# A change to a kernel

A Trainium2 kernel in raw Bass. Each change is traced through the code before it is run; then its result is given, and at the end why.

## The inputs

The reference program's inputs, by name, type and shape:

~~~text
L0_attn_x: float32 [16, 512, 256]
L0_attn_w_qkv: float32 [768, 256]
L0_attn_b_qkv: float32 [768]
L0_attn_w_proj: float32 [256, 256]
L0_attn_b_proj: float32 [256]
L0_attn_pos_independent: float32 [64, 2]
L0_ffn_kernel: bfloat16 [256, 256]
L0_ffn_input_scale: float32 [1]
L0_ffn_kernel_scale: float32 [1]
L0_ffn_bias: bfloat16 [256]
~~~

## The kernel

This version passes the check below. Parts that the changes do not touch are left out, as marked.

~~~python
import itertools
from contextlib import ExitStack
import numpy as np
import concourse.bass as bass
from concourse import mybir
P = 128
B, T, C = 16, 512, 256
H, HD = 16, 16
TT = T // P
CT = C // P
G = 4
HU = H // G
BASE = 2500
EPS = 1e-5
PAIRS = H // 2
ROWS = 4
SLOTS = 12
CHUNKS = 12
ROW = G * SLOTS
WJ = [T - P * j for j in range(TT)]
LAST_SLOT = [3, 7, 11]
QUERY_TILES = [(3,)] * 4 + [(2,)] * 4 + [(1, 0)] * 4
PV_AT = [(1, 0), (2, 3), (3, 3), (0, 0)]
PV_REST_AT = {0: (1, 3), 3: (0, 3)}
MT_AT, FIRST_MT_AT = [(0, 3), (1, 3), (2, 3), (3, 3)], (0, 2)
QK_AT = [(0, 6), (0, 9), (1, 6), (1, 9)]
V_AT = [(2, 6), (2, 9)]
FF_AT = [(2, 0), (2, 0)]
PJ_AT = [(3, 0), (3, 6)]
T_AT = (3, 9)
OUT_AT = 4
FIRST_MT_OUT_AT = (0, 3)
MAX_AT, FIRST_MAX_AT = 2, (0, 1)
QK_HI_AT, QK_LO_AT = [(0, 6), (0, 9), (1, 6), (1, 9)], [(0, 7), (0, 10), (1, 7), (1, 10)]
V_OUT_AT = [(2, 6), (2, 9)]
AH_AT = [(2, 2), (2, 3)]
FF_OUT_AT = [(2, 0), (2, 1)]
RESULT_AT = [(3, 0), (3, 6)]
NORM_AT = [(3, 1), (3, 3), (3, 4), (3, 6)]
XH_AT = [(3, 9), (3, 10)]
XL_AT = [(3, 9), (0, 2)]
INVERT_AT, LAST_INVERT_AT = (0, 8), (2, 11)
LATE_INVERT_AT, LATE_AH_AT = (1, 1), [(2, 4), (2, 5)]
LAST_DENOMINATORS_AT, LAST_INVERSES_AT = (3, 7), (3, 9)
STATS_AT, AGGR_AT = [(0, 6), (0, 6), (1, 3), (1, 3)], (1, 6)
MAGIC_AT, FIRST_MAGIC_AT = [(2, 1), (2, 2), (2, 3)], [(0, 1), (0, 3), (0, 4)]
FIRST_CHUNKS = [0, 1, 4, 5, 8, 9, 2, 3, 6, 7, 10, 11]
KINDS = ("PV", "MT", "QK", "V", "FF", "PJ", "T")
ORDER = [(KINDS[kind], i) for _, kind, i in sorted((at, kind, i) for kind, ats in enumerate(
    (PV_AT, MT_AT, QK_AT, V_AT, FF_AT, PJ_AT, [T_AT, T_AT])) for i, at in enumerate(ats))]
assert len(ORDER) % 2 == 0
MISC_BANK = {job: n % 2 for n, job in enumerate(ORDER)}
MISC_BANK["V", 0], MISC_BANK["V", 1] = MISC_BANK["V", 1], MISC_BANK["V", 0]
MASKED = -1.0e30
LEAST = -3.0e38
Q_HI, K_HI = slice(0, 2), slice(0, 3, 2)
Q_LO, K_LO = 2, 1
E4_LEAST = 2.0 ** -6
E4_MAGIC = 1.5 * 2.0 ** 20
E4_OVER = float(np.finfo(np.float32).max / np.float32(464.0))
F32 = mybir.dt.float32
F32R = mybir.dt.float32r
BF16 = mybir.dt.bfloat16
I32 = mybir.dt.int32
ALU = mybir.AluOpType
ACT = mybir.ActivationFunctionType
AX_X = mybir.AxisListType.X
AX_XY = mybir.AxisListType.XY
def due(jobs, g, k, lag=0):
    return [i for i, (jg, jk) in enumerate(jobs) if SLOTS * jg + jk == SLOTS * g + k - lag]
def position_tables():
    dim = C // 2
    freqs = (1.0 / BASE ** (np.arange(dim, dtype=np.float64) / dim))[: dim - C // 4].astype(np.float32)
    angle = np.arange(T, dtype=np.float64)[None, :] * freqs.astype(np.float64)[:, None]
    c, s = np.cos(angle).reshape(8, 8, T), np.sin(angle).reshape(8, 8, T)
    q = np.concatenate([c, s], axis=1).reshape(P, T)
    k = np.concatenate([c - s, c + s], axis=1).reshape(P, T)
    return [a.reshape(4, 32, T).swapaxes(0, 1).reshape(P, T).astype(np.float32) for a in (q, k)]
def build(nc, x, w_qkv, b_qkv, w_proj, b_proj, pos, ffn_w, s_in, s_k, ffn_b, feat_q, feat_k, out):
    with ExitStack() as ctx:
        def sb(name, shape, dt):
            return ctx.enter_context(nc.sbuf_tensor(name, shape, dt))
        def ps(name, shape):
            return ctx.enter_context(nc.psum_tensor(name, shape, F32))
        def sem(name):
            return ctx.enter_context(nc.semaphore(name))
        STK = sb("stacks", [P, PAIRS, 2, T], F32R)
        EXT = sb("low_features", [P, PAIRS // 2, 2, T], F32R)
        PROBS = sb("probs", [P, HU * (T + sum(WJ))], F32)
        X = sb("x_ring", [P, 4, TT, C], F32)
        XN = sb("xn", [P, TT, C], F32)
        XH = sb("xnT_hi", [P, CT, T], F32R)
        XL = sb("xnT_lo", [P, CT, T], F32R)
        QKP = sb("qk_parts", [P, 2, ROWS, 2, T], F32R)
        VA = sb("v_ones", [P, TT, H, HD, 2], F32)
        VS = sb("v_rows", [P, TT, C], F32)
        OT = sb("out_T", [P, T], F32)
        AS = sb("attn", [P, 2, CT, T], F32)
        DEN = sb("denominators", [P, T // 8], F32)
        RT = sb("last_inverses_T", [P, 2, TT * HU], F32)
        RTX = sb("last_inverses_T_wide", [P, 2, TT * HU, HD], F32)
        RDEN = sb("denominators_inv", [P, T // 8], F32)
        AH = sb("attn_hi", [P, CT, T], F32R)
        AL = sb("attn_lo", [P, CT, T], F32R)
        XB = sb("xnT_bf16", [P, CT, T], BF16)
        QZ = sb("quant_work", [P, 2, CT, T], F32)
        QT, QM = QZ[:, 0], QZ[:, 1]
        QE = XN[:, :, :].rearrange("p t c -> p (t c)").rearrange("p (a n) -> p a n", n=T)
        XQ = sb("xq", [P, CT, T], BF16)
        Y1 = XB[:, :, :].rearrange("p a n -> p (a n)").rearrange("p (t c) -> p t c", c=C)
        MX = sb("row_max", [P, 2, HU * 2 * TT], F32)
        MH = sb("row_max_hi", [P, 2, HU * 2 * TT], F32R)
        SGN = sb("part_sign", [HU * 2 * TT, 2], F32)
        MTS = sb("neg_max_T", [HU * 2 * TT, 2, P], F32R)
        ST6 = sb("bn_six", [P, TT, 6], F32)
        MV = sb("mean_var", [P, TT, 2], F32)
        VE = sb("var_eps", [P, TT], F32)
        RSTD = sb("rstd", [P, TT], F32)
        NH = sb("neg_half", [P, TT], F32)
        NM = sb("neg_mean", [P, TT], F32)
        NMR = sb("neg_mean_rstd", [P, TT], F32)
        WH = sb("w_qkvT_hi", [P, CT, 3 * C], F32R)
        WL = sb("w_qkvT_lo", [P, CT, 3 * C], F32R)
        PH = sb("w_projT_hi", [P, CT, C], F32R)
        PL = sb("w_projT_lo", [P, CT, C], F32R)
        KQ = sb("ffn_w_q", [P, CT, C], BF16)
        IDF = sb("ident_f32", [P, P], F32)
        NID = sb("neg_ident", [P, P], F32R)
        CMQ = sb("causal_mask_q", [P, T], BF16)
        BQ = sb("b_qkv", [P, 6], F32)
        BP = sb("b_proj", [P, C], F32)
        BF = sb("b_ffn", [P, C], BF16)
        SC = sb("ffn_scales", [P, 5], F32)
        POS = sb("pos_col", [P, 1], F32)
        HEAD = sb("same_head", [P, P], F32)
        ROWC = sb("rows_of_head", [P, 4], F32)
        CSUM = sb("const_bias", [P, 2], F32)
        CPART = sb("const_bias_parts", [P, 5, 2], F32)
        CLO = sb("const_bias_hi", [P, 2], F32R)
        RB = QE
# ... lines 141 to 148 left out
        SB_ = [ps(f"score_{i}", [P, 512]) for i in "abc"]
        STB = [ps(f"scoreT_{i}", [P, 512]) for i in "abc"]
        MBS = [ps("misc_a", [P, 512]), ps("misc_b", [P, 512])]
        w_loaded = sem("qk_weights_loaded")
        wv_loaded = sem("v_weights_loaded")
        bq_loaded = sem("qk_bias_loaded")
        bq_scaled = sem("q_bias_scaled")
        bp_ready = sem("v_bias_projected")
        bp_made = sem("biases_added")
        first_pair = sem("first_pair_loaded")
        sign_step = sem("part_sign_steps")
        rows_made = sem("head_rows_made")
        head_made = sem("same_head_steps")
        csum_ready = sem("const_bias_in_psum")
        csum_copied = sem("const_bias_copied")
        cpart_step = sem("const_bias_steps")
        const_made = sem("const_rows_made")
        small_loaded = sem("small_inputs_loaded")
        consts_made = sem("constants_made")
        ident_steps = sem("identity_steps")
        feat_raw = sem("features_loaded_raw")
        setup_T = sem("setup_transposed")
        setup_hi = sem("setup_hi_written")
        setup_lo = sem("setup_lo_written")
        setup_step = sem("setup_vector_steps")
        feat_hi = sem("feature_hi_written")
        feat_parts = sem("feature_parts_made")
        feat_loaded = [sem(f"low_features{g}_loaded") for g in range(2)]
        kq_step = sem("ffn_weight_steps")
        kq_made = sem("ffn_weights_quantised")
        x_loaded = sem("x_loaded")
        bn_done = sem("bn_stats_done")
        mv_done = sem("mean_var_done")
        ve_done = sem("var_eps_done")
        nm_done = sem("neg_mean_done")
        rstd_done = sem("rstd_done")
        nmr_done = sem("neg_mean_rstd_done")
        xn_ready = sem("xn_ready")
        t_ready = sem("xnT_in_psum")
        xb_ready = sem("xnT_bf16_written")
        xh_ready = sem("xnT_hi_written")
        xl_ready = sem("xnT_lo_written")
        qk_ready = sem("qk_in_psum")
        qh_ready = sem("qk_hi_written")
        qc_ready = sem("first_qk_hi_copied")
        ql_ready = sem("qk_lo_written")
        stack_loaded = [sem(f"stack{g}_loaded") for g in range(G)]
        max_loaded = [sem(f"max{g}_in_stack") for g in range(G)]
        s_ready = sem("scores_in_psum")
        max_done = sem("chunk_max_done")
        mh_done = sem("max_hi_written")
        mt_ready = sem("max_T_in_psum")
        mts_ready = sem("max_T_written")
        st_ready = sem("scoresT_in_psum")
        exp_done = sem("exp_done")
        mask_done = sem("probs_masked")
        pv_done = sem("pv_done")
        ot_ready = sem("out_T_written")
        ot_stored = [sem(f"out_T{i}_regrouped") for i in range(2)]
        den_loaded = [sem(f"denominators{i}_regrouped") for i in range(2)]
        rc_ready = sem("denominators_inverted")
        rc_stored = sem("inverses_stored")
        rb_loaded = sem("inverses_spread")
        lt_ready = sem("last_denominators_transposed")
        li_ready = sem("last_denominators_inverted")
        lw_ready = sem("last_inverses_widened")
        ly_ready = sem("last_inverses_in_psum")
        la_ready = sem("last_heads_in_psum")
        lc_ready = sem("last_heads_copied")
        lp_done = sem("last_first_half_projected")
        div_done = sem("attn_divided")
        ah_ready = sem("attn_hi_written")
        al_ready = sem("attn_lo_written")
        v_ready = sem("v_in_psum")
        vs_ready = sem("v_rows_written")
        va_ready = sem("v_beside_ones")
        qt_done = sem("quant_t_done")
        qz_done = sem("quant_over_done")
        qk_magic = sem("quant_guard_done")
        qe_done = sem("quant_exponent_done")
        qm_done = sem("quant_magic_done")
        qr_done = sem("quant_rounded")
        xq_ready = sem("xq_ready")
        ff_ready = sem("ffn_in_psum")
        y1_ready = sem("y1_written")
        y2_ready = sem("y2_written")
        xp_ready = sem("x_plus_bias")
# ... lines 236 to 239 left out
        def probs(g, j):
            if j == 0:
                o, w, at = HU * T * (g % 2), T, slice(0, T)
            elif j == 1:
                o, w, at = 2 * HU * T, WJ[1], slice(0, WJ[1])
            else:
                o, w, at = 2 * HU * T + HU * WJ[1], WJ[2] + WJ[3], slice(0, WJ[2]) if j == 2 else slice(WJ[2], WJ[2] + WJ[3])
            return PROBS[:, o:o + HU * w].rearrange("p (h n) -> p h n", h=HU)[:, :, at]
        def by_pairs(a):
            return a.rearrange("p (i j) -> p j i", j=4)
        def pair_rows(u):
            return slice(u % 4, P, 4)
        def head_rows(h):
            return slice(64 * (h % 2) + h // 2, 64 * (h % 2) + 64, 4)
        def qk_part(m, part):
            at = ((Q_HI, Q_LO), (K_HI, K_LO))[m % 2][part]
            return QKP[:, m // 2, at, m % 2, :]
        def misc_of(kind, i):
            return MBS[MISC_BANK[kind, i]]
        def probs_slot(g, k):
            if k < 8:
                return probs(g, k // 4)[:, k % 4, :]
            o = 2 * HU * T + HU * WJ[1] + (WJ[2] + WJ[3]) * (k % 4)
            return PROBS[:, o:o + WJ[2] + WJ[3]]
        def rows_of(h):
            return slice(64 * (h % 2), 64 * (h % 2) + 64), h // 2
        def max_rows(g, h):
            o, u = 64 * (h % 2), (HU * g + h) // 2
            if g < 2:
                return EXT[o + 32:o + 34, u, 0, :].bitcast(F32)
            return STK[o + 11:o + 16:4, u, 0, :].bitcast(F32)
        def send_max(eng, g, heads=range(HU)):
            for h in heads:
                eng.dma_start(max_rows(g, h), MTS[2 * TT * h:2 * TT * h + 2 * TT, g % 2, :].bitcast(F32)) \
                    .then_inc(max_loaded[g], 16)
        def wait_alone(eng, always, *pairs):
            held = [(s, v if isinstance(v, int) else eng.compute_val(v)) for s, v in pairs]
            eng.wait_ge(*always)
            for s, v in held:
                eng.wait_ge(s, v)
        def send_attn(eng, b, g):
            r = 64 * (g % 2)
            eng.dma_start(attn_row(b)[r:r + HU * HD, g // 2, :], OT[0:P:2, :]).then_inc(ot_stored[g % 2], 16)
            eng.dma_start(DEN[32 * g:32 * g + 32, :], OT[1:P:2 * HD, :]).then_inc(den_loaded[g % 2], 16)
        def store_last(eng, t):
            eng.wait_ge(out_ready, 2 * B + t + 1)
            eng.dma_start(out[B - 1:B, P * t:P * t + P, :].rearrange("o p c -> p (o c)"), x_slot(B - 1)[:, t, :]) \
                .then_inc(out_stored, 16)
        recips = nc.dram_tensor("recips", (H, T), F32, kind="Internal").ap()
        def attn_row(b):
            return AS[:, bass.ds(b % 2, 1), :, :].rearrange("p o a n -> p (o a) n")
        def x_slot(b):
            return X[:, bass.ds(b % 4, 1), :, :].rearrange("p o t c -> p (o t) c")
        block = ctx.enter_context(nc.Block())
        @block.sync
        def _(sp):
            def load_x(b):
                sp.dma_start(x_slot(b), x[bass.ds(b, 1), :, :].rearrange("o (t p) c -> p (o t) c", p=P)) \
                    .then_inc(x_loaded, 16)
            def load_stack(b, g):
                for u in (2 * g, 2 * g + 1):
                    sp.dma_start(STK[:, u, :, :].bitcast(F32), QKP[pair_rows(u), u // 4, :, :, :].bitcast(F32)) \
                        .then_inc(stack_loaded[g], 16)
            def load_max(b, g):
                sp.wait_ge(mts_ready, 4 * b + g + 1)
                send_max(sp, g)
            def regroup(b, g, early):
                if g == 0 and not early:
                    wait_alone(sp, (w_loaded, 16), (al_ready, b), (rc_ready, b), (ot_ready, 4 * b + g + 1))
                else:
                    sp.wait_ge(ot_ready, 4 * b + g + 1)
                send_attn(sp, b, g)
            def store_recips(b):
                wait_alone(sp, (w_loaded, 16), (rc_ready, b + 1), (rb_loaded, 32 * (b + 1)))
                sp.dma_start(recips.rearrange("h (e j) -> (h e) j", e=8), RDEN[:, :]).then_inc(rc_stored, 16)
            def spread_recips(b, last):
                if not last:
                    wait_alone(sp, (w_loaded, 16), (rc_stored, 16 * (b + 1)), (t_ready, 2 * (b + 3)))
                else:
                    sp.wait_ge(rc_stored, 16 * (b + 1))
                    sp.wait_ge(qm_done, 2 * B)
                for ct in range(CT):
                    src = recips[8 * ct:8 * ct + 8, :].unsqueeze(1).broadcast_to([8, HD, T])
                    sp.dma_start(RB[:, ct, :], src).then_inc(rb_loaded, 16)
            def first_heads_recips():
                sp.wait_ge(rc_ready, B)
                sp.wait_ge(rb_loaded, 32 * B)
                sp.dma_start(recips[0:8, :].rearrange("h (e j) -> (h e) j", e=8), RDEN[0:64, :]).then_inc(rc_stored, 16)
                sp.wait_ge(rc_stored, 16 * B)
                sp.wait_ge(div_done, B - 1)
                sp.dma_start(RB[:, 0, :], recips[0:8, :].unsqueeze(1).broadcast_to([8, HD, T])).then_inc(rb_loaded, 16)
            sp.sem_inc(out_stored, 16)
            sp.sem_inc(rb_loaded, 32)
            sp.sem_inc(stack_loaded[0], 16)
            load_x(0)
            sp.dma_start(w_raw[:, 0:4, :], w_qkv[0:2 * C, :].rearrange("(m p) c -> p m c", p=P)).then_inc(w_loaded, 16)
            sp.dma_start(w_raw[:, 4:6, :], w_qkv[2 * C:3 * C, :].rearrange("(m p) c -> p m c", p=P)) \
                .then_inc(wv_loaded, 16)
            sp.dma_start(BQ[:, 4:6], b_qkv[2 * C:3 * C].rearrange("(m p) -> p m", p=P),
                         allow_slow_non_contiguous=True).then_inc(small_loaded, 16)
            sp.dma_start(SC[:, 0:1], s_in.partition_broadcast(P)).then_inc(small_loaded, 16)
# ... lines 341 to 347 left out
            def load_low_features(g):
                for h in range(HU * g, HU * g + HU):
                    o = 64 * (h % 2)
                    sp.dma_start(EXT[o:o + 32, h // 2, :, :].bitcast(F32),
                                 ext_raw[head_rows(h), :, :, :].bitcast(F32)).then_inc(feat_loaded[g], 16)
            sp.wait_ge(feat_parts, 1)
            sp.wait_ge(consts_made, 3)
            load_low_features(0)
            sp.wait_ge(ql_ready, 2)
            sp.wait_ge(qc_ready, 2)
            for u, loaded in enumerate((first_pair, stack_loaded[0])):
                sp.dma_start(STK[:, u, :, :].bitcast(F32), QKP[pair_rows(u), 0, :, :, :].bitcast(F32)).then_inc(loaded, 16)
            load_stack(0, 1)
            sp.wait_ge(ql_ready, 4)
            sp.wait_ge(qc_ready, 4)
            sp.wait_ge(const_made, 2)
            load_low_features(1)
            sp.wait_ge(mts_ready, 1)
            send_max(sp, 0, (0, 1))
            load_stack(0, 2)
            def store_out(b):
                sp.wait_ge(out_ready, 2 * (b + 1))
                sp.dma_start(out[bass.ds(b - 1, 1), :, :].rearrange("o (t p) c -> p (o t) c", p=P),
                             x_slot(b + 3)).then_inc(out_stored, 16)
            def body(b, first, last, load):
                if not first:
                    sp.wait_ge(st_ready, ROW * b)
                load_stack(b, 3)
                if load:
                    if not first:
                        sp.wait_ge(out_stored, 16 * b)
                    sp.wait_ge(x_loaded, 16 * (b + 2))
                    load_x(b + 2)
                if last:
                    load_max(b, 1)
                if not first:
                    regroup(b - 1, 3, False)
                if not last:
                    load_max(b, 1)
                if not first:
                    store_recips(b - 1)
                if not last:
                    wait_alone(sp, (w_loaded, 16), (st_ready, ROW * b + SLOTS),
                               (ql_ready, 4 * (b + 1) + 2))
                    load_stack(b + 1, 0)
                if not first:
                    spread_recips(b - 1, last)
                load_max(b, 2)
                regroup(b, 0, first)
                if not last:
                    wait_alone(sp, (w_loaded, 16), (st_ready, ROW * b + 2 * SLOTS))
                    load_stack(b + 1, 1)
                load_max(b, 3)
                regroup(b, 1, first)
                if last:
                    first_heads_recips()
                if not last:
                    wait_alone(sp, (w_loaded, 16), (st_ready, ROW * b + 3 * SLOTS),
                               (ql_ready, 4 * (b + 1) + 4))
                    load_stack(b + 1, 2)
                if not last:
                    load_max(b + 1, 0)
                regroup(b, 2, first)
                if not first and not last:
                    store_out(b)
            body(0, True, False, True)
            with sp.Fori(1, B - 2) as b:
                body(b, False, False, True)
            body(B - 2, False, False, False)
            body(B - 1, False, True, False)
            store_out(B - 1)
            for t in (0, 2):
                store_last(sp, t)
            sp.wait_ge(out_stored, 16 * (B + 4))
        @block.tensor
        def _(pe):
            mm = nc.tensor.matmul
            bank_read = [None, None]
            def done(kind, i, b):
                return {"V": (vs_ready, 2 * b + i + 3), "T": (xl_ready, 2 * b + i + 5),
                        "QK": (ql_ready, 4 * b + i + 5), "FF": (y1_ready, 2 * b + i + 1),
                        "PV": (ot_ready, 4 * b + (i + 1) % G), "PJ": (out_ready, 2 * b + i + 1), "MT": (mts_ready, 4 * b + i + 2)}[kind]
            def misc(kind, i, b):
                n = MISC_BANK[kind, i]
                if bank_read[n]:
                    pe.wait_ge(*bank_read[n])
                bank_read[n] = done(kind, i, b)
                return MBS[n]
            def split3(o, a, b_, n):
                (ah, al), (bh, bl) = a, b_
                for ct in range(CT):
                    for i, (l, r) in enumerate(((ah, bh), (ah, bl), (al, bh))):
                        last = mm(o, l(ct), r(ct), start=(ct == 0 and i == 0), stop=(ct == CT - 1 and i == 2))
                return last
            def job_T(b, ct):
                if ct == 0:
                    pe.wait_ge(xn_ready, TT * (b + 1))
                bank = misc("T", ct, b - 2)
                for t in range(TT):
                    last = nc.tensor.transpose(bank[:, P * t:P * t + P], XN[:, t, P * ct:P * ct + P], IDF[:, :])
                last.then_inc(t_ready, 1)
            def job_QK(b, m):
                col = P * [0, 2, 1, 3][m]
                if m == 0:
                    pe.wait_ge(xl_ready, 2 * (b + 1))
                bank = misc("QK", m, b - 1)
                split3(bank[:, :], (lambda ct: WH[:, ct, col:col + P], lambda ct: WL[:, ct, col:col + P]),
                       (lambda ct: XH[:, ct, :], lambda ct: XL[:, ct, :]), T).then_inc(qk_ready, 1)
            def by_tokens(bank, i, ah, al, bh, bl):
                for t in (2 * i, 2 * i + 1):
                    o = bank[:, C * (t % 2):C * (t % 2) + C]
                    last = split3(o, (lambda ct: ah[:, ct, P * t:P * t + P], lambda ct: al[:, ct, P * t:P * t + P]),
                                  (bh, bl), C)
                return last
            def job_V(b, i):
                by_tokens(misc("V", i, b - 1), i, XH, XL, lambda ct: WH[:, ct, 2 * C:3 * C], lambda ct: WL[:, ct, 2 * C:3 * C]) \
                    .then_inc(v_ready, 1)
            def job_PJ(b, i):
                if i == 0:
                    pe.wait_ge(al_ready, b + 2)
                by_tokens(misc("PJ", i, b + 1), i, AH, AL, lambda ct: PH[:, ct, :], lambda ct: PL[:, ct, :]).then_inc(pj_ready, 1)
            def job_FF(b, i):
                if i == 0:
                    pe.wait_ge(xq_ready, b + 1)
                    pe.wait_ge(kq_made, 1)
                bank = misc("FF", i, b)
                for t in (2 * i, 2 * i + 1):
                    for ct in range(CT):
                        last = mm(bank[:, C * (t % 2):C * (t % 2) + C], XQ[:, ct, P * t:P * t + P], KQ[:, ct, :],
                                  start=(ct == 0), stop=(ct == CT - 1))
                last.then_inc(ff_ready, 1)
            def job_MT(b, g):
                pe.wait_ge(mh_done, 4 * b + g + 1)
                bank = misc("MT", (g - 1) % G, b if g else b - 1)
                mm(bank[0:HU * 2 * TT, 0:P], MX[:, g % 2, :], IDF[:, :], start=True, stop=False, is_transpose=True)
                mm(bank[0:HU * 2 * TT, 0:P], MH[:, g % 2, :], NID[:, :], start=False, stop=True).then_inc(mt_ready, 1)
            def scores(b, g, c, n=None):
                early = n is not None
                n = CHUNKS * g + c if n is None else n
                rows, u = rows_of(HU * g + (c % 4 ^ 1))
                if c == 0 and not early:
                    pe.wait_ge(stack_loaded[g], 32 * (b + 1))
                if n >= 3 or not early:
                    pe.wait_ge(max_done, ROW * b + n - 2)
                o = 0
                for qt in QUERY_TILES[c]:
                    w = P * (qt + 1)
                    last = mm(SB_[n % 3][:, o:o + w], STK[rows, u, 0, P * qt:P * qt + P], STK[rows, u, 1, 0:w],
                              start=True, stop=True)
                    o += w
                    if qt == QUERY_TILES[c][-1]:
                        last.then_inc(s_ready, 1)
                    yield
            def scores_T(b, g, k, first):
                n = SLOTS * g + k
                rows, u = rows_of(HU * g + k % 4)
                if k == 0:
                    if isinstance(b, int) and b == 0 and g < 2:
                        pe.wait_ge(feat_loaded[g], 64)
                    pe.wait_ge(max_loaded[g], 64 * (b + 1))
                if n >= 3 or not first:
                    pe.wait_ge(exp_done, ROW * b + n - 2)
                tiles = [k // 4] if k < 8 else [2, 3]
                o = 0
                for j in tiles:
                    bank = STB[n % 3][:, o:o + WJ[j]]
                    o += WJ[j]
                    last = mm(bank, STK[rows, u, 1, P * j:P * j + P], STK[rows, u, 0, P * j:T], start=True, stop=(g >= 2))
                    if g < 2:
# ... lines 517 to 522 left out
            def in_turn(*streams):
                streams = list(streams)
                while streams:
                    streams = [x for x in streams if next(x, streams) is not streams]
            def pv(b, g, tiles, then):
# ... lines 528 to 531 left out
                elif then and g < 3:
                    job_MT(*then)
                bank = misc_of("PV", g)
                for j in tiles:
                    pe.wait_ge(mask_done, 12 * b + 3 * g + min(j, 2) + 1)
# ... lines 537 to 547 left out
            def warm(n, bank):
                for _ in range(n):
                    mm(bank[:, :], CMQ[:, 0:P], CMQ[:, :], start=True, stop=True)
            pe.wait_ge(ident_steps, 5)
            warm(8, SB_[0])
            pe.wait_ge(w_loaded, 16)
            for ct in range(CT):
                for m in range(4):
# ... lines 556 to 566 left out
            pe.wait_ge(feat_raw, 48)
            mm(STB[1][:, 0:2], HEAD[:, :], POS[:, 0:1].broadcast_to([P, 2]), start=True, stop=True).then_inc(csum_ready, 1)
            warm(8, STB[2])
            pe.wait_ge(setup_lo, 2)
# ... lines 571 to 584 left out
            def project_bias():
                pe.wait_ge(setup_lo, 4)
                pe.wait_ge(bq_scaled, 1)
                for ct in range(CT):
                    for i, w in enumerate((PH, PL)):
                        last = mm(STB[0][:, 0:C], BQ[:, 4 + ct:5 + ct].broadcast_to([P, P]), w[:, ct, :].bitcast(F32),
                                  start=(ct == 0 and i == 0), stop=(ct == CT - 1 and i == 1))
                last.then_inc(bp_ready, 1)
            def warm_halves(n):
                for _ in range(n):
                    for half, bank in ((slice(0, 64), STB[2]), (slice(64, P), STB[1])):
                        mm(bank[:, :], STK[half, 0, 1, 0:P], STK[half, 0, 0, :], start=True, stop=True)
            job_V(0, 1)
            pe.wait_ge(first_pair, 16)
            for n, c in enumerate(FIRST_CHUNKS):
                if n == CHUNKS // 2:
                    pe.wait_ge(stack_loaded[0], 32)
# ... lines 602 to 626 left out
            def last_denominators(g):
                pe.wait_ge(ot_ready, 4 * (B - 1) + g + 1)
                for t in range(TT):
                    o = HU * (TT * (g - 2) + t)
                    last = mm(SB_[2][:, o:o + HU], OT[:, P * t:P * t + P], IDF[:, 1:P:2 * HD], start=True, stop=True)
                last.then_inc(lt_ready, 1)
            def last_inverses(g):
                r = 64 * (g % 2)
                pe.wait_ge(lw_ready, g - 1)
                for t in range(TT):
                    last = mm(SB_[0][r:r + 64, P * t:P * t + P], RTX[:, g - 2, HU * t:HU * t + HU, :].rearrange("p h d -> p (h d)"),
                              IDF[:, :], start=True, stop=True)
                last.then_inc(ly_ready, 1)
            def body(b, first, last, more):
                if not first and not last:
                    for n in range(2):
                        job = [x for x in ORDER if MISC_BANK[x] == n][-1]
                        bank_read[n] = done(*job, b - 1)
                for g in range(G):
                    nb, ng = (b, g + 2) if g < 2 else (b + 1, g - 2)
                    ahead = not (last and g >= 2)
                    for k in range(SLOTS):
                        pb, pg = (b, g - 1) if g else (b - 1, 3)
                        if ahead:
                            in_turn(scores_T(b, g, k, first), scores(nb, ng, k))
                        else:
                            in_turn(scores_T(b, g, k, first))
                        if not (first and g == 0):
                            then = None if last and g in (0, 3) else (b, g + 1) if g < 3 else (b + 1, 0)
                            if (g, k) == PV_AT[pg]:
                                pv(pb, pg, range(1) if pg in PV_REST_AT else range(TT), None if pg in PV_REST_AT else then)
                            if pg in PV_REST_AT and (g, k) == PV_REST_AT[pg]:
                                pv(pb, pg, range(1, TT), then)
                        if (first or last) and (g, k) == FIRST_MT_AT:
                            job_MT(b, 1)
                        if last and (g, k) == LAST_DENOMINATORS_AT:
                            pe.wait_ge(max_done, ROW * B)
                            last_denominators(2)
                        if last and (g, k) == LAST_INVERSES_AT:
                            last_inverses(2)
                        if not last:
                            for i in due(QK_AT, g, k):
                                job_QK(b + 1, i)
                            for i in due(V_AT, g, k):
                                job_V(b + 1, i)
                        for i in due(FF_AT, g, k):
                            job_FF(b, i)
                        if not first:
                            for i in due(PJ_AT, g, k):
                                job_PJ(b - 1, i)
                        if (g, k) == T_AT and more:
                            for i in range(CT):
                                job_T(b + 2, i)
            body(0, True, False, True)
            with pe.Fori(1, B - 2) as b:
                body(b, False, False, True)
            body(B - 2, False, False, False)
            body(B - 1, False, True, False)
            pv(B - 1, 3, range(TT), None)
            banks = STB + [MBS[1 - MISC_BANK["PV", 3]]]
            everything, first_half, last_half = (slice(0, P), 0), (slice(0, 64), 1), (slice(64, P), 1)
            def last_PJ(part, a, w, start=False, stop=False, signal=None):
                rows, ct = part
                for t in range(TT):
                    last = mm(banks[t][:, 0:C], a[rows, ct, P * t:P * t + P], w[rows, ct, :], start=start, stop=stop)
                    if signal is not None:
                        last.then_inc(signal, 1)
            pe.wait_ge(exp_done, ROW * B)
            pe.wait_ge(out_ready, 2 * B)
            pe.wait_ge(ah_ready, 2 * B - 1)
            last_PJ(everything, AH, PH, start=True)
            last_PJ(everything, AH, PL)
            last_denominators(3)
            mm(SB_[1][64:P, :], IDF[:, 0:P:2], OT[:, :], start=True, stop=True).then_inc(la_ready, 1)
            pe.wait_ge(al_ready, B + 1)
            last_PJ(everything, AL, PH)
            last_inverses(3)
            pe.wait_ge(ah_ready, 2 * B)
            last_PJ(first_half, AH, PH)
            last_PJ(first_half, AH, PL)
            pe.wait_ge(al_ready, B + 2)
            last_PJ(first_half, AL, PH, signal=lp_done)
            pe.wait_ge(lp_done, TT)
            pe.wait_ge(ah_ready, 2 * B + 1)
            last_PJ(last_half, AH, PH)
            last_PJ(last_half, AH, PL)
            pe.wait_ge(al_ready, B + 3)
            last_PJ(last_half, AL, PH, stop=True, signal=pj_ready)
        @block.scalar
        def _(act):
            A = nc.scalar.activation
            act.dma_start(fq_raw, feat_q).then_inc(feat_raw, 16)
            act.dma_start(fk_raw, feat_k).then_inc(feat_raw, 16)
            act.dma_start(POS[:, :], pos.rearrange("a b -> (a b)").rearrange("(p o) -> p o", o=1)) \
                .then_inc(feat_raw, 16)
            for m in range(4):
                act.dma_start(BQ[:, m:m + 1], b_qkv[P * m:P * m + P].rearrange("(j i) -> i j", j=4),
                              allow_slow_non_contiguous=True).then_inc(bq_loaded, 16)
            def V_evac(b, i, n=None):
                act.wait_ge(v_ready, 2 * b + (i if n is None else n) + 1)
                if i == 0 and not (isinstance(b, int) and b == 0):
                    act.wait_ge(va_ready, b)
                A(VS[:, 2 * i:2 * i + 2, :], misc_of("V", i)[:, :].rearrange("p (t c) -> p t c", c=C), ACT.Copy).then_inc(vs_ready, 1)
            def XH_evac(b, ct):
                act.wait_ge(t_ready, 2 * b + ct + 1)
                A(XH[:, ct, :], misc_of("T", ct)[:, :], ACT.Copy).then_inc(xh_ready, 1)
            def XB_evac(b, ct):
                A(XB[:, ct, :], misc_of("T", ct)[:, :], ACT.Copy).then_inc(xb_ready, 1)
            def QK_evac(b, m):
                act.wait_ge(qk_ready, 4 * b + m + 1)
                for g in ((0, 1) if m < 2 else (2, 3)):
                    act.wait_ge(stack_loaded[g], 32 * b)
                bias = [0, 2, 1, 3][m]
                A(qk_part(m, 0), misc_of("QK", m)[:, :].unsqueeze(1).broadcast_to([P, 2, T]), ACT.Identity, bias=BQ[:, bias:bias + 1]).then_inc(qh_ready, 1)
            def max_hi(b, g):
                act.wait_ge(max_done, ROW * b + CHUNKS * (g + 1))
                whole = MX[:, g % 2, :].rearrange("p (h i t) -> p h i t", i=2, t=TT)[:, :, 1, :]
                both = MH[:, g % 2, :].rearrange("p (h i t) -> p i h t", i=2, t=TT)
                A(both, whole.unsqueeze(1).broadcast_to([P, 2, HU, TT]), ACT.Copy).then_inc(mh_done, 1)
            def max_T(b, g):
                if isinstance(b, int) and b == 0 and g == 0:
                    act.wait_ge(sign_step, 2)
                act.wait_ge(mt_ready, 4 * b + g + 1)
                A(MTS[:, g % 2, :], misc_of("MT", (g - 1) % G)[0:HU * 2 * TT, 0:P], ACT.Copy, scale=SGN[:, 1:2]) \
                    .then_inc(mts_ready, 1)
            def normalise(b, t):
                if t == 0:
                    act.wait_ge(t_ready, 2 * b)
                    if not (isinstance(b, int) and b == 1):
                        act.wait_ge(qm_done, 2 * b)
                wait_alone(act, (w_loaded, 16), (nmr_done, b + 1))
                A(XN[:, t, :], x_slot(b)[:, t, :], ACT.Identity, scale=RSTD[:, t:t + 1], bias=NMR[:, t:t + 1]) \
                    .then_inc(xn_ready, 1)
            for ct in range(CT):
                act.wait_ge(setup_T, ct + 1)
                A(WH[:, ct, 0:C], SB_[ct][:, 0:C], ACT.Copy, scale=HD ** -0.5)
                A(WH[:, ct, C:2 * C], SB_[ct][:, C:2 * C], ACT.Copy).then_inc(setup_hi, 1)
            act.wait_ge(bq_loaded, 64)
            A(BQ[:, 0:2], BQ[:, 0:2], ACT.Copy, scale=HD ** -0.5).then_inc(bq_scaled, 1)
            act.wait_ge(nmr_done, 1)
            for t in range(TT):
                A(XN[:, t, :], x_slot(0)[:, t, :], ACT.Identity, scale=RSTD[:, t:t + 1], bias=NMR[:, t:t + 1]) \
                    .then_inc(xn_ready, 1)
            for ct in range(CT):
                XH_evac(0, ct)
            act.wait_ge(csum_ready, 1)
            A(CSUM[:, :], STB[1][:, 0:2], ACT.Copy).then_inc(csum_copied, 1)
            for ct in range(CT):
                act.wait_ge(xl_ready, ct + 1)
                XB_evac(0, ct)
            act.wait_ge(bq_scaled, 1)
            def first_QK_evac(m):
                act.wait_ge(qk_ready, m + 1)
                bias = [0, 2, 1, 3][m]
                A(qk_part(m, 0)[:, 0, :], misc_of("QK", m)[:, :], ACT.Identity, bias=BQ[:, bias:bias + 1]).then_inc(qh_ready, 1)
                act.wait_ge(qh_ready, m + 1)
                A(qk_part(m, 0)[:, 1, :], qk_part(m, 0)[:, 0, :].bitcast(F32), ACT.Copy).then_inc(qc_ready, 1)
            for m in (0, 1):
                first_QK_evac(m)
            act.wait_ge(setup_T, 3)
            A(WH[:, :, 2 * C:3 * C], SB_[2][:, :].rearrange("p (a c) -> p a c", c=C), ACT.Copy).then_inc(setup_hi, 1)
            for m in (2, 3):
                first_QK_evac(m)
            for t in range(TT):
                normalise(1, t)
            for n, i in enumerate((1, 0)):
                V_evac(0, i, n)
            max_hi(0, 0)
# ... lines 795 to 797 left out
            act.wait_ge(setup_T, 4)
            A(PH[:, :, :], STB[0][:, :].rearrange("p (a c) -> p a c", c=C), ACT.Copy).then_inc(setup_hi, 1)
            act.wait_ge(qz_done, 1)
            for ct in range(CT):
# ... lines 802 to 804 left out
            def out_T(b, g, skip_wait):
                act.wait_ge(pv_done, 4 * b + g + 1)
                if not skip_wait:
                    before = (g - 1) % 2, 16 * (2 * b + (g + 1) // 2)
                    act.wait_ge(ot_stored[before[0]], before[1])
                    act.wait_ge(den_loaded[before[0]], before[1])
                if g == 3 and isinstance(b, int) and b == B - 1:
                    act.wait_ge(lt_ready, 1)
                A(OT[:, :], misc_of("PV", g)[:, :], ACT.Copy).then_inc(ot_ready, 1)
            def attn_hi(b, ct):
                if ct == 0:
                    act.wait_ge(div_done, b + 1)
                    act.wait_ge(pj_ready, 2 * (b + 1))
                A(AH[:, ct, :], attn_row(b)[:, ct, :], ACT.Copy).then_inc(ah_ready, 1)
            def body(b, first, last, more):
                for g in range(G):
                    for k in range(SLOTS):
# ... lines 822 to 840 left out
                        if not last:
                            for i in due(QK_HI_AT, g, k):
                                QK_evac(b + 1, i)
                            for i in due(V_OUT_AT, g, k):
# ... lines 845 to 856 left out
                        for i in due(FF_OUT_AT, g, k):
                            act.wait_ge(ff_ready, 2 * b + i + 1)
                            if i == 0 and not last:
                                act.wait_ge(qz_done, b + 2)
                            A(Y1[:, 2 * i:2 * i + 2, :], misc_of("FF", i)[:, :].rearrange("p (t c) -> p t c", c=C),
                              ACT.Identity, scale=SC[:, 3:4]).then_inc(y1_ready, 1)
            body(0, True, False, True)
            with act.Fori(1, B - 2) as b:
# ... lines 865 to 868 left out
            def last_hi(n, rows, ct):
                act.wait_ge(div_done, B + n)
                A(AH[rows, ct, :], last_attn[rows, ct, :], ACT.Copy).then_inc(ah_ready, 1)
            act.wait_ge(pj_ready, 2 * B)
            last_hi(0, slice(0, P), 0)
            last_hi(1, slice(0, 64), 1)
            out_T(B - 1, 3, False)
            act.wait_ge(la_ready, 1)
            A(last_attn[64:P, 1, :], SB_[1][64:P, :], ACT.Copy).then_inc(lc_ready, 1)
            last_hi(2, slice(64, P), 1)
            for t in (1, 3):
                store_last(act, t)
        @block.vector
        def _(dve):
            V = nc.vector
            def stats(b, t):
                if t == 0:
                    dve.wait_ge(x_loaded, 16 * (b + 1))
                V.bn_stats(ST6[:, t, :], x_slot(b)[:, t, :]).then_inc(bn_done, 1)
            def aggregate(b):
                if not (isinstance(b, int) and b == 0):
                    dve.wait_ge(ve_done, b)
                    dve.wait_ge(nm_done, b)
                for t in range(TT):
                    wait_alone(dve, (x_loaded, 16), (bn_done, 4 * b + t + 1))
                    V.bn_aggr(MV[:, t, :], ST6[:, t, :]).then_inc(mv_done, 1)
            def T_lo(b, ct):
                if isinstance(b, int) and b == 0:
                    dve.wait_ge(xh_ready, ct + 1)
                else:
                    dve.wait_ge(xb_ready, 2 * b + ct + 1)
                V.tensor_tensor(XL[:, ct, :], misc_of("T", ct)[:, :], XH[:, ct, :].bitcast(F32), ALU.subtract) \
                    .then_inc(xl_ready, 1)
            def QK_lo(b, m):
                bias = [0, 2, 1, 3][m]
                dve.wait_ge(qh_ready, 4 * b + m + 1)
                V.scalar_tensor_tensor(out=qk_part(m, 1), in0=misc_of("QK", m)[:, :], scalar=BQ[:, bias:bias + 1],
                                       in1=qk_part(m, 0)[:, 0, :].bitcast(F32), op0=ALU.add, op1=ALU.subtract) \
                    .then_inc(ql_ready, 1)
            def chunk_max(b, g, c, n=None):
                n, h, o = CHUNKS * g + c if n is None else n, c % 4 ^ 1, 0
                wait_alone(dve, (x_loaded, 16), (s_ready, ROW * b + n + 1))
                for qt in QUERY_TILES[c]:
                    w = P * (qt + 1)
                    bank = SB_[n % 3][:, o:o + w]
                    o += w
                    last = V.tensor_tensor_reduce(bank, bank, CMQ[:, T - w:T], 1.0, LEAST, ALU.add, ALU.max,
                                                  MX[:, g % 2, 8 * h + 4 + qt:8 * h + 5 + qt])
                last.then_inc(max_done, 1)
            def invert(b):
                for i in range(2):
                    dve.wait_ge(den_loaded[i], 32 * (b + 1))
                V.reciprocal(RDEN[:, :], DEN[:, :]).then_inc(rc_ready, 1)
            def result(b, i):
                dve.wait_ge(pj_ready, 2 * b + i + 3)
                dve.wait_ge(xy_ready, b + 1)
                xs = x_slot(b + 4)[:, 2 * i:2 * i + 2, :]
                V.tensor_tensor(xs, misc_of("PJ", i)[:, :].rearrange("p (t c) -> p t c", c=C), xs, ALU.add) \
                    .then_inc(out_ready, 1)
            def quant_magic(b, part):
# ... lines 929 to 942 left out
            def then(ins):
                step[0] += 1
                ins.then_inc(setup_step, 1)
                dve.wait_ge(setup_step, step[0])
# ... lines 947 to 991 left out
            dve.wait_ge(consts_made, 1)
            for n, c in enumerate(FIRST_CHUNKS):
                chunk_max(0, 0, c, n)
            dve.wait_ge(kq_step, 3)
# ... lines 996 to 1010 left out
            def invert_last(g):
                dve.wait_ge(lt_ready, g - 1)
                o = HU * TT * (g - 2)
                V.reciprocal(RT[:, g - 2, :], SB_[2][:, o:o + HU * TT]).then_inc(li_ready, 1)
                dve.wait_ge(li_ready, g - 1)
                V.tensor_copy(RTX[:, g - 2, :, :], RT[:, g - 2, :].unsqueeze(2).broadcast_to([P, TT * HU, HD])).then_inc(lw_ready, 1)
            def body(b, first, last, more):
                for g in range(G):
                    nb, ng = (b, g + 2) if g < 2 else (b + 1, g - 2)
                    ahead = not (last and g >= 2)
                    for k in range(SLOTS):
                        if ahead:
                            chunk_max(nb, ng, k)
                        if not last:
                            for i in due(XL_AT, g, k):
                                if not (first and g == 0) and (g < 3 or more):
                                    T_lo(b + 1 if g < 3 else b + 2, i)
                            for i in due(QK_LO_AT, g, k):
                                QK_lo(b + 1, i)
                        if not first:
# ... lines 1031 to 1057 left out
            def last_lo(n, rows, ct):
                dve.wait_ge(ah_ready, 2 * B - 1 + n)
                V.tensor_tensor(AL[rows, ct, :], at[rows, ct, :], AH[rows, ct, :].bitcast(F32), ALU.subtract).then_inc(al_ready, 1)
# ... lines 1061 to 1080 left out
        def _(pool):
            GP = nc.gpsimd
            def rstd(b):
                if isinstance(b, int) and b == 0:
                    pool.wait_ge(mv_done, 4)
                else:
                    wait_alone(pool, (ident_steps, 3), (mv_done, 4 * b + 4), (nmr_done, b))
                GP.tensor_scalar(VE[:, :], MV[:, :, 1], 1.0, EPS, ALU.mult, ALU.add).then_inc(ve_done, 1)
                pool.wait_ge(ve_done, b + 1)
                GP.tensor_tensor(RSTD[:, :], VE[:, :], NH[:, :], ALU.pow).then_inc(rstd_done, 1)
                GP.tensor_scalar(NM[:, :], MV[:, :, 0], -1.0, 0.0, ALU.mult, ALU.add).then_inc(nm_done, 1)
                pool.wait_ge(nm_done, b + 1)
                pool.wait_ge(rstd_done, b + 1)
                GP.tensor_tensor(NMR[:, :], NM[:, :], RSTD[:, :], ALU.mult).then_inc(nmr_done, 1)
            def quant_scale(b):
                if isinstance(b, int) and b == 0:
                    pool.wait_ge(xb_ready, 2)
                else:
                    wait_alone(pool, (ident_steps, 3), (xb_ready, 2 * (b + 1)), (xq_ready, b))
                GP.tensor_scalar(QT, XB[:, :, :], SC[:, 2:3], 1.0, ALU.mult, ALU.mult).then_inc(qt_done, 1)
                GP.tensor_scalar(QM, XB[:, :, :], SC[:, 2:3], E4_OVER, ALU.mult, ALU.mult).then_inc(qz_done, 1)
                wait_alone(pool, (ident_steps, 3), (qz_done, b + 1))
                GP.tensor_scalar(QM, QM, 0.0, E4_MAGIC, ALU.mult, ALU.add).then_inc(qk_magic, 1)
            def quant_round(b):
                pool.wait_ge(qm_done, 2 * (b + 1))
                GP.tensor_tensor(QT, QT, QM, ALU.add).then_inc(qr_done, 1)
            def quant_write(b):
                pool.wait_ge(qr_done, b + 1)
                pool.wait_ge(ff_ready, 2 * b)
                GP.tensor_tensor(XQ[:, :, :], QT, QM, ALU.subtract).then_inc(xq_ready, 1)
            def mask(b, g, i):
                wait_alone(pool, (ident_steps, 3), (exp_done, ROW * b + SLOTS * g + LAST_SLOT[i] + 1))
                for j in ((0,), (1,), (2, 3))[i]:
                    d = probs(g, j)[:, :, 0:P]
                    last = GP.affine_select(out=d, in_=d, compare_op=ALU.is_ge, fill=0.0, base=0,
                                            pattern=[[0, HU], [1, P]], channel_multiplier=-1)
                last.then_inc(mask_done, 1)
            def ffn_bias(b):
                pool.wait_ge(y1_ready, 2 * (b + 1))
                GP.tensor_tensor(Y1[:, :, :], Y1[:, :, :], BF[:, :].unsqueeze(1).broadcast_to([P, TT, C]),
                                 ALU.add).then_inc(y2_ready, 1)
            def add_ffn(b):
                pool.wait_ge(y2_ready, b + 1)
                pool.wait_ge(xp_ready, b + 1)
                xs = x_slot(b + 4)
                GP.tensor_tensor(xs, xs, Y1[:, :, :], ALU.add).then_inc(xy_ready, 1)
            def add_bias(b):
                pool.wait_ge(xn_ready, TT * (b + 1))
                pool.wait_ge(bp_made, 1)
                xs = x_slot(b)
                GP.tensor_tensor(xs, xs, BP[:, :].unsqueeze(1).broadcast_to([P, TT, C]), ALU.add) \
                    .then_inc(xp_ready, 1)
            def v_beside_ones(b):
                if isinstance(b, int) and b == 0:
                    pool.wait_ge(vs_ready, 2)
                else:
                    wait_alone(pool, (ident_steps, 3), (vs_ready, 2 * (b + 1)), (pv_done, 4 * b))
                GP.tensor_scalar(VA[:, :, :, :, 0].rearrange("p t h d -> p (t h d)"), VS[:, :, :].rearrange("p t c -> p (t c)"),
                                 1.0, 0.0, ALU.mult, ALU.add).then_inc(va_ready, 1)
            def divide(b):
                at = attn_row(b)
                wait_alone(pool, (ident_steps, 3), (rb_loaded, 32 * (b + 2)), (ot_stored[0], 32 * (b + 1)),
                           (ot_stored[1], 32 * (b + 1)))
                GP.tensor_tensor(at, at, RB, ALU.mult).then_inc(div_done, 1)
            def attn_parts(b):
                at = attn_row(b)
                wait_alone(pool, (ident_steps, 3), (ah_ready, 2 * (b + 1)))
                GP.tensor_tensor(AL[:, :, :], at, AH[:, :, :].bitcast(F32), ALU.subtract) \
                    .then_inc(al_ready, 1)
            def const_rows():
                def row(d, n):
                    return ROWC[:, d:d + 1].broadcast_to([P, n])
                q, k = QKP[:, 1, ROWS - 1, 0, :], QKP[:, 1, ROWS - 1, 1, :]
                pool.wait_ge(rows_made, 1)
# ... lines 1155 to 1163 left out
                pool.wait_ge(cpart_step, 6)
                GP.tensor_tensor(k, CPART[:, 3, 0:1].broadcast_to([P, T]), CPART[:, 4, 0:1].broadcast_to([P, T]), ALU.add) \
                    .then_inc(const_made, 1)
            pool.sem_inc(al_ready, 1)
# ... lines 1168 to 1185 left out
            rstd(0)
            for step, (sign, base) in enumerate(((1, 0), (-1, HD - 1))):
                pool.wait_ge(head_made, step + 1)
                GP.affine_select(out=HEAD[:, :], in_=HEAD[:, :], compare_op=ALU.is_ge, fill=0.0, base=base,
# ... lines 1190 to 1238 left out
_INS = ["L0_attn_x", "L0_attn_w_qkv", "L0_attn_b_qkv", "L0_attn_w_proj", "L0_attn_b_proj",
        "L0_attn_pos_independent", "L0_ffn_kernel", "L0_ffn_input_scale", "L0_ffn_kernel_scale", "L0_ffn_bias"]
def kernel(**inputs):
# ... lines 1242 to 1247 left out
    def give(name, a):
        arrays[name] = a
        args.append(nc.dram_tensor(name, a.shape, _mybir.dt.from_np(a.dtype), kind="ExternalInput").ap())
# ... lines 1251 to 1254 left out
    args.append(nc.dram_tensor("out", (B, T, C), F32, kind="ExternalOutput").ap())
# ... lines 1256 to 1259 left out
~~~

## The check

Each version is built for the chip and then run in the instruction-level simulator with its race detector on. The run must end, and the outputs must be finite and agree with the reference within bounds. A version can fail by a data race, a semaphore race, a deadlock, NaN or inf, wrong values, a read of memory that it has not written, or a refusal by the build. The simulator fills memory that was never written with NaN and refuses most reads of bytes that still belong to an earlier tile.

## Change 1, to the kernel above

~~~diff
--- before.py
+++ after.py
@@ -31,7 +31,7 @@
 OUT_AT = 4
 FIRST_MT_OUT_AT = (0, 3)
 MAX_AT, FIRST_MAX_AT = 2, (0, 1)
-QK_HI_AT, QK_LO_AT = [(0, 6), (0, 9), (1, 6), (1, 9)], [(0, 7), (0, 10), (1, 7), (1, 10)]
+QK_HI_AT, QK_LO_AT = [(0, 6), (0, 9), (1, 6), (1, 9)], [(0, 7), (0, 10), (1, 7), (1, 9)]
 V_OUT_AT = [(2, 6), (2, 9)]
 AH_AT = [(2, 2), (2, 3)]
 FF_OUT_AT = [(2, 0), (2, 1)]
@@ -190,6 +190,7 @@
         xl_ready = sem("xnT_lo_written")
         qk_ready = sem("qk_in_psum")
         qh_ready = sem("qk_hi_written")
+        k_second = sem("last_k_hi_second")
         qc_ready = sem("first_qk_hi_copied")
         ql_ready = sem("qk_lo_written")
         stack_loaded = [sem(f"stack{g}_loaded") for g in range(G)]
@@ -403,7 +404,7 @@
                     first_heads_recips()
                 if not last:
                     wait_alone(sp, (w_loaded, 16), (st_ready, ROW * b + 3 * SLOTS),
-                               (ql_ready, 4 * (b + 1) + 4))
+                               (ql_ready, 4 * (b + 1) + 4), (k_second, b + 1))
                     load_stack(b + 1, 2)
                 if not last:
                     load_max(b + 1, 0)
@@ -466,11 +467,13 @@
                 if i == 0:
                     pe.wait_ge(al_ready, b + 2)
                 by_tokens(misc("PJ", i, b + 1), i, AH, AL, lambda ct: PH[:, ct, :], lambda ct: PL[:, ct, :]).then_inc(pj_ready, 1)
-            def job_FF(b, i):
+            def job_FF(b, i, k_read):
                 if i == 0:
                     pe.wait_ge(xq_ready, b + 1)
                     pe.wait_ge(kq_made, 1)
                 bank = misc("FF", i, b)
+                if i == 1 and k_read:
+                    pe.wait_ge(k_second, b + 1)
                 for t in (2 * i, 2 * i + 1):
                     for ct in range(CT):
                         last = mm(bank[:, C * (t % 2):C * (t % 2) + C], XQ[:, ct, P * t:P * t + P], KQ[:, ct, :],
@@ -670,7 +673,7 @@
                             for i in due(V_AT, g, k):
                                 job_V(b + 1, i)
                         for i in due(FF_AT, g, k):
-                            job_FF(b, i)
+                            job_FF(b, i, not last)
                         if not first:
                             for i in due(PJ_AT, g, k):
                                 job_PJ(b - 1, i)
@@ -737,7 +740,12 @@
                 for g in ((0, 1) if m < 2 else (2, 3)):
                     act.wait_ge(stack_loaded[g], 32 * b)
                 bias = [0, 2, 1, 3][m]
-                A(qk_part(m, 0), misc_of("QK", m)[:, :].unsqueeze(1).broadcast_to([P, 2, T]), ACT.Identity, bias=BQ[:, bias:bias + 1]).then_inc(qh_ready, 1)
+                if m == 3:
+                    for n, written in enumerate((qh_ready, k_second)):
+                        A(qk_part(m, 0)[:, n, :], misc_of("QK", m)[:, :], ACT.Identity, bias=BQ[:, bias:bias + 1]).then_inc(written, 1)
+                else:
+                    A(qk_part(m, 0), misc_of("QK", m)[:, :].unsqueeze(1).broadcast_to([P, 2, T]), ACT.Identity,
+                      bias=BQ[:, bias:bias + 1]).then_inc(qh_ready, 1)
             def max_hi(b, g):
                 act.wait_ge(max_done, ROW * b + CHUNKS * (g + 1))
                 whole = MX[:, g % 2, :].rearrange("p (h i t) -> p h i t", i=2, t=TT)[:, :, 1, :]
~~~

### Trace

1. The hunks, in order.
- `QK_LO_AT[3]` moves from (1, 10) to (1, 9): VectorE issues `QK_lo(b + 1, 3)` one slot earlier. It reads `misc_of("QK", 3)` and `qk_part(3, 0)[:, 0, :]`, waits on `qh_ready` and increments `ql_ready`.
- A new semaphore, `k_second`.
- SP waits for `k_second >= b + 1` before `load_stack(b + 1, 2)`.
- `job_FF` gains `k_read`; for `i == 1` the PE waits for `k_second >= b + 1` before its matmuls into `misc("FF", 1, b)`.
- The call passes `k_read = not last`.
- `QK_evac` for `m == 3` becomes two activations, each reading the whole bank `misc_of("QK", 3)[:, :]`. The first writes `qk_part(3, 0)[:, 0, :]` and increments `qh_ready`; the second writes `[:, 1, :]` and increments `k_second`.

2. Which bank is QK 3? Sorting `ORDER` by (slot, kind) gives: PV3 (0,0), MT0 (0,3), QK0 (0,6), QK1 (0,9), PV0 (1,0), MT1 (1,3), QK2 (1,6), QK3 (1,9), FF0 (2,0), FF1 (2,0), PV1 (2,3), MT2 (2,3), V0, V1, and so on. QK3 has index 7, so it uses `misc_b`. FF0 has index 8 (`misc_a`) and FF1 has index 9 (`misc_b`). FF1 is the next writer of QK3's bank.

3. Operands of the new activations. For m = 3, `qk_part(3, 0)` is `QKP[:, 1, slice(0, 3, 2), 1, :]`, rows 0 and 2, shape [128, 2, 512]. Index n selects a [128, 512] row. The input is a [128, 512] fp32 PSUM bank, and the bias is `BQ[:, 3:4]`. A ScalarE read of PSUM with an SBUF output and a per-partition bias pointer is legal, and the shapes agree. Both rows get the same function of the same input as before, so the values do not change. `qk_part(3, 1)` is row `K_LO = 1`, disjoint from rows 0 and 2.

4. Counts of `k_second`. `QK_evac(b + 1, i)` runs in `body(b)` under `if not last`, so b = 0..14 each add one: after body 0 the value is 1, after body 7 it is 8, after body 14 it is 15. The setup uses `first_QK_evac`, which adds nothing. SP and the PE each wait for b + 1 in `body(b)`, both only when `not last`: 1, 8 and 15 for those trips. Every wait is met by exactly one increment. `qh_ready` still gains one per m. The value after `QK_evac(1, 3)` is 4 from setup plus 4, which is 8, and `QK_lo(1, 3)` waits for `4 * 1 + 3 + 1 = 8`.

5. Can the new waits form a cycle? ScalarE's pair at slot (1, 9) waits on `qk_ready >= 4 * (b + 1) + 4`, given by the PE at (1, 9), and on `stack_loaded[2]` and `stack_loaded[3]` at `32 * (b + 1)`, given by `load_stack(b, 2)` and `load_stack(b, 3)`. The PE's new wait is at (2, 0), later in its stream than `job_QK(b + 1, 3)`. SP's new wait is later in its stream than both loads. The old code already waited at both places for `ql_ready >= 4b + 8`, which depends on `qh_ready` from the same point of ScalarE's stream. The second activation has no wait of its own, so `k_second` follows without further dependence.

6. Does the move of `QK_lo` to (1, 9) block VectorE? At (1, 9) it issues `chunk_max(nb, ng, 9)` and then waits on `qh_ready`. The PE reaches `job_QK(b + 1, 3)` after `scores(nb, ng, 9)`, which needs `max_done >= ROW * b + n - 2`, a count VectorE produced slots earlier. The bank wait there is `done("MT", 1, b)`, an increment of `mts_ready` by ScalarE. The ScalarE lines for the exponentials in `body` are left out, as are some VectorE lines. In the printed lines ScalarE needs nothing from VectorE beyond slot (1, 9) before `QK_evac`. No cycle shows.

7. Is the overwrite of `misc_b` by FF1 ordered after both readers? `misc("FF", 1, b)` waits on `bank_read[1] = done("QK", 3, b) = (ql_ready, 4b + 8)`, which covers the VectorE read and, through `qh_ready`, the first activation. The added `pe.wait_ge(k_second, b + 1)` covers the second activation. In the last body no QK job runs, so nothing needs covering there. That hazard is closed.

8. Are the DMA reads of `QKP` ordered? For g = 2, `load_stack(b + 1, 2)` reads u = 4 and 5, `QKP[pair_rows(u), 1, :, :, :]`, which includes row 2 written by the second activation. The new `(k_second, b + 1)` wait sits directly before it. `load_stack(b + 1, 3)` comes later on the same SP sequencer, at the top of the next body, behind that wait. In the other direction, the second activation overwrites bytes that the previous loads read; the `stack_loaded` waits for g = 2 and 3 precede both activations in `QK_evac`. SBUF ordering holds both ways.

9. Is the VectorE read of the bank ordered against the second activation? `QK_lo` has one wait:
`dve.wait_ge(qh_ready, 4 * b + m + 1)`
and then reads `in0=misc_of("QK", m)[:, :]`. Before the change, `qh_ready` rose when ScalarE's only read of the bank completed, so the two engines took turns. Now `qh_ready` rises at the end of the first activation, and the second activation, next in ScalarE's queue with no wait, reads the same `misc_of("QK", 3)[:, :]`.

10. Trip b = 0: the first activation completes and `qh_ready` becomes 8. ScalarE runs the second read of `misc_b`, 128 partitions by 512 columns. VectorE, parked at (1, 9), passes its wait and reads the same bank in all four quadrants. VectorE never waits on `k_second`, and the second activation does not wait on `ql_ready`. The same holds at b = 7 (`qh_ready` 36) and b = 14 (`qh_ready` 64). The earlier `chunk_max` wait on `s_ready` for slot (1, 9) gives no order either, since the PE issues those scores before `job_QK(b + 1, 3)`.

11. Do two reads conflict? The Trainium skill, page "PSUM — Partial Sum Buffer", states that two engines on one bank and quadrant at once raise `PSUM_COLLISION`, that a ScalarE read with a VectorE read is included, and that colliding readers mostly get wrong data. Guarding must be by bank and quadrant. The pair in step 10 is unguarded, and the move to (1, 9) makes the two reads start at nearly the same moment.

12. Weighing. Counts, operand legality, the FF1 overwrite and the stack loads all close, in steps 3 to 8. The open fault is the unordered ScalarE and VectorE reads of `misc_b`, missing an edge on every schedule and first met in body 0 at slot (1, 9). The check counts a PSUM bank conflict as a data race. The remaining doubt is whether the detector reports a pair of reads; the Trainium skill does not say. The forecast is a data race reported at that bank.

Verdict before the run: it fails with a data race (chance of passing: 22 in 100).

### Result

The version failed with a data race.

~~~text
PsumBankConflict: PSUM bank conflict (core 0): DVE READ(misc_b) and the earlier Activation READ(misc_b) both use PSUM bank 7, partitions 0-31, and nothing orders them: the earlier instruction is Activation instruction #77 and engine DVE is only synchronized with Activation instructions through #76.
Prior Instruction I-2856 : ACT Activation out=[dt.float32r@qk_parts_set+6656:[[8192, 128], [1, 512]]] in=[dt.float32@misc_b_set:[[512, 128], [1, 512]], dt.float32@b_qkv_set+3:[[6, 128], [1, 1]], 1, 0] func=ActivationFunctionType.Identity  update:S[last_k_hi_second]++1
Current Instruction I-3933 : DVE TensorScalarPtr wait:S[qk_hi_written]>=8 out=[dt.float32r@qk_parts_set+5632:[[8192, 128], [1, 512]]] in=[dt.float32@misc_b_set:[[512, 128], [1, 512]], dt.float32@b_qkv_set+3:[[6, 128], [1, 1]], dt.float32@qk_parts_set+4608:[[8192, 128], [1, 512]]] op0=AluOpType.add reverse0=False op1=AluOpType.subtract reverse1=False apply_transpose=False is_tensor_scalar_addr=False is_scalar_tensor_tensor=True is_tensor_tensor_scan=False negate_second_output=False  update:S[qk_lo_written]++1
~~~

## Trying a fix

Steps 9 and 10 found this: Activation #77 reads `misc_b` and increments `k_second`; the DVE wait `qk_hi_written` >= 8 covers only #76. A repair must keep #77 off the bank; copying row 0 from SBUF after `qh_ready` does so and keeps the early `QK_lo` start.

~~~diff
--- before.py
+++ after.py
@@ -742,6 +742,7 @@
                 bias = [0, 2, 1, 3][m]
                 if m == 3:
-                    for n, written in enumerate((qh_ready, k_second)):
-                        A(qk_part(m, 0)[:, n, :], misc_of("QK", m)[:, :], ACT.Identity, bias=BQ[:, bias:bias + 1]).then_inc(written, 1)
+                    A(qk_part(m, 0)[:, 0, :], misc_of("QK", m)[:, :], ACT.Identity, bias=BQ[:, bias:bias + 1]).then_inc(qh_ready, 1)
+                    act.wait_ge(qh_ready, 4 * b + m + 1)
+                    A(qk_part(m, 0)[:, 1, :], qk_part(m, 0)[:, 0, :].bitcast(F32), ACT.Copy).then_inc(k_second, 1)
                 else:
                     A(qk_part(m, 0), misc_of("QK", m)[:, :].unsqueeze(1).broadcast_to([P, 2, T]), ACT.Identity,
~~~

The bank then has one ScalarE reader, which `qh_ready` orders before `QK_lo`. Both engines afterwards only read row 0 in SBUF. The added wait is met by the activation just before it, 8 in the first trip. Its copy has the form used in `first_QK_evac`, so values should hold. `k_second` still guards the stack loads. The remaining risk is a second race at left-out lines around slot (1, 9), which looks small. Chance of passing: 91 in 100.

The patched version passed the check.

The pass confirms that the detector finds no unordered pair at `misc_b` and that the outputs computed with the copied row agree with the reference within the bounds; the patched version was not run on a chip. Keeping #77 off the bank is one repair, not the only one: ordering the second activation's read against `QK_lo`, with a VectorE wait on `k_second` or a ScalarE wait on `ql_ready`, would also order the pair. The patch cures the fault and keeps `QK_lo` at (1, 9). It gives up the two activations' independence, since the second waits for the first. The PE's `k_second` wait in `job_FF` is now more order than the bank needs: `ql_ready` already follows both readers.

## Why change 1 failed

Two engines may not use one PSUM bank and quadrant unordered, reads against reads included: the Trainium skill, page "PSUM — Partial Sum Buffer". Before the change `qh_ready` rose on ScalarE's only read of the bank, which protected `QK_lo`.

On a chip, if the two reads overlapped, the result would be harmed: that page reports `PSUM_COLLISION` and mostly wrong data for colliding readers; not run on a chip.

The trace in hindsight. Steps 9 to 11 decided it, by the real cause; what they say of the missing order and of the conflict between two reads holds. The counts 36 and 64 recompute as 4·8 + 4 and 4·15 + 4. The result settles step 12's doubt: the detector reports a pair of reads. Step 6 rested partly on left-out ScalarE and VectorE lines; the patched version keeps `QK_lo` at (1, 9), which supports it in the simulator. Step 11's "nearly the same moment" was a timing guess that no run shows; the missing order alone decides.

To carry over. When one PSUM read on an engine is split into several, check that each of them is ordered, before or after, against every use of the same bank and quadrant by another engine, even where both engines only read. A semaphore on the first read does not cover the later ones: let the other engine wait for the last, make the later reads wait for the other engine, or take them off the bank.
